# A change to a kernel

A Trainium2 kernel in Tile for eight cores. Each change is traced through the code before it is run; then its result is given, and at the end why.

## The kernel

This version passes the check below. Parts that the changes do not touch are left out, as marked.

~~~python
import concourse.bass as bass
import concourse.tile as tile
from concourse import mybir
from concourse.libnrt import get_dma_mask_from_physical, logical_to_physical_core_id
from concourse.kernels.custom_comms.mesh import tile_mesh_allgather_device
BF = mybir.dt.bfloat16
F32 = mybir.dt.float32
F16 = mybir.dt.float16
I32 = mybir.dt.int32
I16 = mybir.dt.int16
I8 = mybir.dt.int8
U32 = mybir.dt.uint32
ACT = mybir.ActivationFunctionType
ALU = mybir.AluOpType
AX = mybir.AxisListType
ET = mybir.EngineType
GROUPS = [list(range(8))]
KV = 77
SAFE = 128
def input_shard_spec():
    return {
        "x": (("core_a", "core_b"), "hbm", None),
        "ctx_768": (("core_a", "core_b"), None, None),
    }
def kernel(tc, ins, outs):
    nc = tc.nc
    out = outs[0]
    with (
        tc.sbuf_pool(name="const", bufs=1) as cp,
        tc.sbuf_pool(name="work", bufs=1) as wp,
        tc.sbuf_pool(name="rot", bufs=2) as rp,
        tc.psum_pool(name="psA", bufs=2) as pa,
        tc.psum_pool(name="psB", bufs=3) as pb,
        tc.psum_pool(name="psC", bufs=1) as pc,
    ):
        _body(tc, nc, ins, out, cp, wp, rp, pa, pb, pc)
def _body(tc, nc, ins, out, cp, wp, rp, pa, pb, pc):
    ins = {k: v[:] for k, v in ins.items()}
    V, S, G, T = nc.vector, nc.scalar, nc.gpsimd, nc.tensor
    def psA(dtype=F32, shape=None, name="psA"):
        return pa.tile(shape or [128, 2, 512], dtype, name=name, tag="A")
    def psB(dtype=F32, shape=None, name="psB"):
        return pb.tile(shape or [128, 512], dtype, name=name, tag="B")
    def psC(dtype=F32, shape=None, name="psC"):
        return pc.tile(shape or [128, 512], dtype, name=name, tag="C")
    def bg(n=4000):
        return tc.high_priority(offset=-n)
    def ct(shape, dtype, name):
        return cp.tile(shape, dtype, name=name)
    x_sb = ct([128, 4, 256], BF, "x_sb")
# ... lines 51 to 53 left out
    def wload(name, k, n, eng=nc.sync, nm=None, cols=None, tag=None):
        src = ins[name]
        p = src.shape[0] // k
        t = cp.tile([p, k, n], BF, name=nm or name, tag=tag or nm or name)
        s = src if cols is None else src[:, cols[0]:cols[1]]
        eng.dma_start(out=t[:], in_=s.rearrange("(k p) n -> p k n", p=p))
        return t
# ... lines 61 to 71 left out
    Wo0 = wload("L0_xattn_Wo", 2, 256)
    Wg = wload("L0_ffn_Wg", 2, 8)
    bb = ct([128, 3, 256], BF, "bb")
    for i, nm in enumerate(("L0_xattn_bo", "L1_xattn_b_out", "L1_ffn_b_out")):
# ... lines 76 to 78 left out
    Win = wload("L1_ffn_W_in", 2, 1024)
    Wout = wload("L1_ffn_W_out", 8, 256)
# ... lines 81 to 85 left out
    def load_experts(es):
        for e in es:
            if e % 2 == 0:
                load_experts.grp = cp.tile([128, 4, 2048], BF, name=f"mw{e}", tag=f"mw{e // 2}")
            grp = load_experts.grp
            w1 = grp[:, (e % 2) * 2, :].rearrange("p (k f) -> p k f", k=2)
            nc.sync.dma_start(out=w1, in_=ins["L0_ffn_W1"][e].rearrange("(k p) f -> p k f", p=128))
            w2 = grp[:, (e % 2) * 2 + 1, :].rearrange("p (k f) -> p k f", k=8)
            nc.sync.dma_start(out=w2, in_=ins["L0_ffn_W2"][e].rearrange("(k p) f -> p k f", p=128))
            W1.append(w1)
            W2.append(w2)
# ... lines 97 to 99 left out
    ident = ct([128, 128], BF, "ident")
    G.memset(ident[:], 0.0)
    G.affine_select(out=ident[:], in_=ident[:], compare_op=ALU.not_equal, fill=1.0, base=0,
                    pattern=[[-1, 128]], channel_multiplier=1)
    ident16 = ct([128, 128], F16, "ident16")
    G.memset(ident16[:], 0.0)
    G.affine_select(out=ident16[:], in_=ident16[:], compare_op=ALU.not_equal, fill=1.0, base=0,
                    pattern=[[-1, 128]], channel_multiplier=1)
# ... lines 108 to 115 left out
    G.affine_select(out=M0[:], in_=M0[:], compare_op=ALU.is_ge, fill=0.0, base=0,
                    pattern=[[-16, 8]], channel_multiplier=1)
    G.affine_select(out=M0[:], in_=M0[:], compare_op=ALU.is_ge, fill=0.0, base=15,
                    pattern=[[16, 8]], channel_multiplier=-1)
# ... lines 120 to 123 left out
    MV = ct([128, 10, 16], BF, "MV")
    G.memset(MV[:], 1.0)
    G.affine_select(out=MV[:], in_=MV[:], compare_op=ALU.is_ge, fill=0.0, base=0,
                    pattern=[[128, 10], [-77, 16]], channel_multiplier=1)
    G.affine_select(out=MV[:], in_=MV[:], compare_op=ALU.is_ge, fill=0.0, base=76,
                    pattern=[[-128, 10], [77, 16]], channel_multiplier=-1)
    U = ct([128, 128], BF, "U")
    G.memset(U[:], 1.0)
    G.affine_select(out=U[:], in_=U[:], compare_op=ALU.is_gt, fill=0.0, base=0,
                    pattern=[[1, 128]], channel_multiplier=-1)
# ... lines 134 to 138 left out
    G.tensor_copy(out=identf[:], in_=ident[:])
# ... lines 140 to 144 left out
    def ln_tiles(nm):
        return (wp.tile([128, 4, 6], F32, name=nm + "st"), wp.tile([128, 4, 2], F32, name=nm + "mv"),
                wp.tile([128, 4], F32, name=nm + "rs"), wp.tile([128, 4], F32, name=nm + "nm"))
    def ln_stats(src, tiles, c):
        st, mv = tiles[0:2]
        V.bn_stats(out=st[:, c, :], in_=src[:, c, :])
        V.bn_aggr(out=mv[:, c, :], in_=st[:, c, :])
    def ln_rs(tiles, lo, hi):
        st, mv, rs, nm = tiles
        S.activation(rs[:, lo:hi], mv[:, lo:hi, 1], ACT.Ln, bias=eps[:])
        S.activation(rs[:, lo:hi], rs[:, lo:hi], ACT.Exp, scale=-0.5)
        V.scalar_tensor_tensor(out=nm[:, lo:hi], in0=mv[:, lo:hi, 0], scalar=-1.0, in1=rs[:, lo:hi],
                               op0=ALU.mult, op1=ALU.mult)
    def ln_apply(src, dst, tiles, c, eng):
        st, mv, rs, nm = tiles
        if eng == "v":
            V.tensor_scalar(out=dst[:, c, :], in0=src[:, c, :], scalar1=mv[:, c, 0:1], scalar2=rs[:, c:c + 1],
                            op0=ALU.subtract, op1=ALU.mult)
        else:
            S.activation(dst[:, c, :], src[:, c, :], ACT.Identity, bias=nm[:, c:c + 1], scale=rs[:, c:c + 1])
    def groups(ns):
        out = []
        for i, n in enumerate(ns):
            if out and out[-1][2] == n:
                out[-1] = (out[-1][0], i + 1, n)
            else:
                out.append((i, i + 1, n))
        return out
    def cpy(eng, out, in_):
        if eng == "s":
            S.copy(out=out, in_=in_)
        else:
            V.tensor_copy(out=out, in_=in_)
    def transpose_half(dst, src, h, eng, bias=None):
        f16 = src.dtype == F16
        ps = psB(F16 if f16 else BF, [128, 2, 512])
        for c in range(2):
            for k in range(2):
                T.transpose(ps[:, k, c * 128:(c + 1) * 128], src[:, 2 * h + c, k * 128:(k + 1) * 128],
                            ident16[:] if f16 else ident[:])
        if bias is None:
            cpy(eng, dst[:, :, h * 256:(h + 1) * 256], ps[:, :, 0:256])
        else:
            V.tensor_scalar(out=dst[:, 0, h * 256:(h + 1) * 256], in0=ps[:, 0, 0:256], scalar1=bias[:, 0:1], scalar2=None,
                            op0=ALU.add)
            S.activation(dst[:, 1, h * 256:(h + 1) * 256], ps[:, 1, 0:256], ACT.Identity, bias=bias[:, 1:2])
    def regs(engines, src, mn, mxv):
        why = "sums of at most 512 tokens of this core"
        _, vals = nc.values_load_multi_w_load_instructions(
            src, engines=engines, min_val=mn, max_val=mxv, skip_runtime_bounds_check_because=why)
        return vals
    def flag(rec, nm):
        ok = wp.tile([128, 64], BF, name=nm + "ok")
        r2 = rec[:].rearrange("p c h -> p (c h)")
        V.tensor_scalar(out=ok[:], in0=r2, scalar1=1e-30, scalar2=None, op0=ALU.is_ge)
        V.scalar_tensor_tensor(out=ok[:], in0=r2, scalar=1e25, in1=ok[:], op0=ALU.is_le, op1=ALU.mult)
        ps = psB()
        T.matmul(ps[0:1, 0:64], lhsT=ones[:, 0:1], rhs=ok[:], start=True, stop=True)
        fl = wp.tile([1, 1], I32, name=nm + "fl")
        V.tensor_reduce(out=fl[:], in_=ps[0:1, 0:64], axis=AX.X, op=ALU.min)
        return fl
    def unsafe(fl):
        return regs([ET.PE, ET.Activation, ET.DVE], fl[0:1, 0:1], 0, 128)[0] < SAFE
    def softmax_rows(sf, halves):
        n = 16 // halves
        m = wp.tile([128, 16], F32, name="gmax")
# ... lines 211 to 217 left out
        pb_ = wp.tile([128, 1280], BF, name="gp", tag="b8a")
# ... lines 219 to 224 left out
    S.copy(out=ctxT[:], in_=psx[0:96, 0:256].rearrange("p (k c) -> p k c", k=2)[:, :, 0:KV])
    V.tensor_copy(out=cpad[:, :, 256:256 + KV], in_=psx[0:96, 0:256].rearrange("p (k c) -> p k c", k=2)[:, :, 0:KV])
# ... lines 227 to 229 left out
    V.tensor_copy(out=bT0[:], in_=psb[:, 0:8])
    bqT, bkT, bvT = bT0[:, 0:2], bT0[:, 2:4], bT0[:, 6:8]
    ln0 = ln_tiles("ln0")
    xn0 = wp.tile([128, 4, 256], F16, name="xn0", tag="u1")
    xT0 = wp.tile([128, 2, 512], F16, name="xT0", tag="u2")
# ... lines 235 to 241 left out
    for m in range(2):
        ps = psB()
        for k in range(2):
            T.matmul(ps[:, 0:KV], lhsT=Wk0[:, k, m * 128:(m + 1) * 128], rhs=ctxT[:, k, :], start=k == 0, stop=k == 1)
        kT = rp.tile([128, KV], F16, name="kT0")
        V.tensor_scalar(out=kT[:], in0=ps[:, 0:KV], scalar1=bkT[:, m:m + 1], scalar2=None, op0=ALU.add)
        (V, G)[m].tensor_tensor(out=kbd0[:, m, 0:616].rearrange("p (i c) -> p i c", c=KV),
                        in0=kT[:].unsqueeze(1).to_broadcast([128, 8, KV]),
                        in1=M0[:].unsqueeze(2).to_broadcast([128, 8, KV]), op=ALU.mult)
    qT0 = wp.tile([128, 2, 512], F16, name="qT0", tag="u3")
    for m in range(2):
        ps = psB()
# ... lines 254 to 259 left out
    PT0 = wp.tile([128, 10, 512], BF, name="PT0", tag="pt")
    for jj in range(5):
        ps = psA()
# ... lines 263 to 274 left out
        ps = psB()
# ... lines 276 to 285 left out
    tg = ct([128, 4], F32, "tg")
# ... lines 287 to 289 left out
    V.tensor_scalar(out=tg[:], in0=tg[:], scalar1=1.0, scalar2=None, op0=ALU.add)
    V.reciprocal(tg[:], tg[:])
    V.tensor_scalar(out=tg[:], in0=tg[:], scalar1=-2.0, scalar2=1.0, op0=ALU.mult, op1=ALU.add)
    xTr = wp.tile([128, 2, 512], BF, name="xTr", tag="u5")
    for k in range(2):
        ps = psC(BF, [128, 1024])
# ... lines 296 to 298 left out
    ps = psC()
# ... lines 300 to 302 left out
    wgs = ct([128, 2, 2, 8], BF, "wgs")
    V.scalar_tensor_tensor(out=wgf[:], in0=ps[:, 0:8].unsqueeze(1).to_broadcast([128, 2, 8]), scalar=-1.0 / 256.0,
                           in1=Wg[:], op0=ALU.mult, op1=ALU.add)
    V.tensor_copy(out=wgs[:, :, 0, :], in_=wgf[:])
    V.tensor_tensor(out=wgs[:, :, 1, :], in0=wgf[:], in1=wgs[:, :, 0, :], op=ALU.subtract)
    boB = ct([128, 2, 128], BF, "boB")
    V.tensor_copy(out=boB[:], in_=bT0[:, 4:6].unsqueeze(2).to_broadcast([128, 2, 128]))
    woT = ct([128, 2, 256], BF, "woT")
    ps = psC(BF, [128, 1024])
    for k in range(2):
        for m in range(2):
            T.transpose(ps[:, k * 256 + m * 128:k * 256 + (m + 1) * 128], Wo0[:, m, k * 128:(k + 1) * 128], ident[:])
    cpy("v", woT[:], ps[:, 0:512].rearrange("p (k n) -> p k n", k=2))
    ps = psC()
    for m in range(2):
        for i, (k, s) in enumerate([(0, 0), (0, 1), (1, 0), (1, 1)]):
            T.matmul(ps[:, m * 8:(m + 1) * 8], lhsT=woT[:, k, m * 128:(m + 1) * 128], rhs=wgs[:, k, s, :],
                     start=i == 0, stop=i == 3)
    for i, (k, s) in enumerate([(0, 0), (0, 1), (1, 0), (1, 1)]):
        T.matmul(ps[:, 16:24], lhsT=boB[:, k, :], rhs=wgs[:, k, s, :], start=i == 0, stop=i == 3)
    wwf = ct([128, 2, 8], F32, "wwf")
    wws = ct([128, 2, 2, 8], BF, "wws")
    V.tensor_scalar(out=wwf[:], in0=ps[:, 0:16].rearrange("p (m e) -> p m e", m=2), scalar1=tg[:, 0:1], scalar2=None,
                    op0=ALU.mult)
    V.tensor_copy(out=wws[:, :, 0, :], in_=wwf[:])
    V.tensor_tensor(out=wws[:, :, 1, :], in0=wwf[:], in1=wws[:, :, 0, :], op=ALU.subtract)
    blog = ct([128, 8], F32, "blog")
    V.tensor_scalar(out=blog[:], in0=ps[:, 16:24], scalar1=tg[:, 0:1], scalar2=None, op0=ALU.mult)
    tgb = ct([128, 3, 256], F32, "tgb")
    for i, g in enumerate((0, 1, 3)):
        G.tensor_scalar(out=tgb[:, i, :], in0=bb[:, i, :], scalar1=tg[:, g:g + 1], scalar2=None, op0=ALU.mult)
    on0 = wp.tile([128, 4, 256], F16, name="on0", tag="u4")
    oT0 = wp.tile([128, 2, 512], F16, name="oT0", tag="u6")
    x1 = wp.tile([128, 4, 256], F32, name="x1", tag="f1")
    for c in range(4):
        G.tensor_tensor(out=x1[:, c, :], in0=x_sb[:, c, :], in1=tgb[:, 0, :], op=ALU.add)
    xh1 = wp.tile([128, 4, 256], BF, name="xh1")
    ln1 = ln_tiles("ln1")
    xTs = wp.tile([128, 2, 1280], BF, name="xTs")
    G.memset(xTs[:, :, 1024:1280], 0.0)
    rec0 = wp.tile([128, 4, 16], F32, name="rec0")
    def pv0(c):
        ps = psB()
        for m in range(2):
            for j in range(5):
                h0, h1 = hr0[j]
                T.matmul(ps[:, m * 136 + h0 * 17:m * 136 + (h1 + 1) * 17], lhsT=PT0[:, m * 5 + j, c * 128:(c + 1) * 128],
                         rhs=Vbd0[:, m * 5 + j, 0:h1 - h0 + 1, :].rearrange("p i d -> p (i d)"),
                         start=m + j == 0, stop=m * 5 + j == 9, skip_group_check=True)
        pv = ps[:, 0:272].rearrange("p (h d) -> p h d", d=17)
        rec = rec0[:, c, :]
        V.reciprocal(rec, pv[:, :, 16])
        V.tensor_tensor(out=on0[:, c, :].rearrange("p (h d) -> p h d", d=16), in0=pv[:, :, 0:16],
                        in1=rec.unsqueeze(2).to_broadcast([128, 16, 16]), op=ALU.mult)
    lg = wp.tile([128, 4, 8], F32, name="lg")
    mx = wp.tile([128, 4, 8], F32, name="mx")
    ix = wp.tile([128, 4, 8], U32, name="ix")
    ixf = wp.tile([128, 4, 2], F32, name="ixf")
    oh = wp.tile([128, 2, 4, 2, 8], BF, name="oh")
    sel = wp.tile([128, 2, 4, 8], BF, name="sel")
    sp = wp.tile([128, 4, 2, 8], F32, name="sp")
    sl = wp.tile([128, 4, 2], F32, name="sl")
    tots = wp.tile([128, 2, 4, 8], F32, name="tots")
    def wo0(c):
        ps = psB()
        for k in range(2):
            T.matmul(ps[:, 0:256], lhsT=oT0[:, k, c * 128:(c + 1) * 128], rhs=Wo0[:, k, :], start=k == 0, stop=k == 1)
        V.scalar_tensor_tensor(out=x1[:, c, :], in0=ps[:, 0:256], scalar=tg[:, 0:1], in1=x1[:, c, :],
                               op0=ALU.mult, op1=ALU.add)
        ln_stats(x1, ln1, c)
    fl0 = []
    def route(flagged):
        for c in range(4):
            pv0(c)
            if flagged and c == 3:
                fl0.append(flag(rec0, "f0"))
            if c % 2:
                transpose_half(oT0, on0, c // 2, None, bvT)
        psl = psB()
        for c in range(4):
            ck = slice(c * 128, (c + 1) * 128)
            lst = [(xTr[:, k, ck], wgs[:, k, s, :]) for k in range(2) for s in range(2)]
            lst += [(oT0[:, k, ck], wws[:, k, s, :]) for k in range(2) for s in range(2)]
            for i, (l, r) in enumerate(lst):
                T.matmul(psl[:, c * 8:c * 8 + 8], lhsT=l, rhs=r, start=i == 0, stop=i == len(lst) - 1)
        V.tensor_tensor(out=lg[:], in0=psl[:, 0:32].rearrange("p (c e) -> p c e", e=8),
                        in1=blog[:].unsqueeze(1).to_broadcast([128, 4, 8]), op=ALU.add)
        for c in range(4):
            V.max(out=mx[:, c, :], in_=lg[:, c, :])
        for c in range(4):
            V.max_index(out=ix[:, c, :], in_max=mx[:, c, :], in_values=lg[:, c, :])
        V.tensor_copy(out=ixf[:], in_=ix[:, :, 0:2])
        for i, op in enumerate((ALU.is_equal, ALU.is_gt)):
            V.tensor_tensor(out=oh[:, i], in0=iota8[:].unsqueeze(1).unsqueeze(1).to_broadcast([128, 4, 2, 8]),
                            in1=ixf[:].unsqueeze(3).to_broadcast([128, 4, 2, 8]), op=op)
        V.tensor_tensor(out=sel[:], in0=oh[:, :, :, 0, :], in1=oh[:, :, :, 1, :], op=ALU.add)
        psp = psB()
        T.matmul(psp[:, 0:32], lhsT=U[:], rhs=sel[:, 0].rearrange("p c e -> p (c e)"), start=True, stop=False)
        T.matmul(psp[:, 0:32], lhsT=ones[:], rhs=sel[:, 1].rearrange("p c e -> p (c e)"), start=False, stop=True)
        T.matmul(psp[:, 32:96], lhsT=ones[:], rhs=sel[:].rearrange("p i c e -> p (i c e)"), start=True, stop=True)
        for c in range(4):
            wo0(c)
            if c % 2:
                ln_rs(ln1, c - 1, c + 1)
        V.tensor_tensor(out=sp[:], in0=oh[:, 0], in1=psp[:, 0:32].rearrange("p (c e) -> p c e", e=8).unsqueeze(2)
                        .to_broadcast([128, 4, 2, 8]), op=ALU.mult)
        V.tensor_reduce(out=sl[:], in_=sp[:], axis=AX.X, op=ALU.add)
        S.copy(out=tots[:], in_=psp[:, 32:96].rearrange("p (i c e) -> p i c e", i=2, c=4))
    route(True)
    wqT = cp.tile([128, 8, 256], BF, name="wqT", tag="wqT")
    ps = psA(BF, [128, 2048])
    for i in range(8):
        for k in range(2):
            T.transpose(ps[:, i * 256 + k * 128:i * 256 + (k + 1) * 128], Wq1[:, k, i * 128:(i + 1) * 128], ident[:])
    for hf in range(2):
        S.copy(out=wqT[:, hf * 4:(hf + 1) * 4, :], in_=ps[:, hf * 1024:(hf + 1) * 1024].rearrange("p (i d) -> p i d", i=4))
    kT1 = wp.tile([128, 8, KV], BF, name="kT1")
    ps = psA()
    for m in range(8):
        for k in range(2):
            T.matmul(ps[:, m // 4, (m % 4) * 128:(m % 4) * 128 + KV], lhsT=Wkv1[:, k, m * 128:(m + 1) * 128],
                     rhs=ctxT[:, k, :], start=k == 0, stop=k == 1)
    S.copy(out=kT1[:], in_=ps[:].rearrange("p a (i c) -> p (a i) c", i=4)[:, :, 0:KV])
    QK = ct([128, 2, 1280], BF, "QK")
    G.memset(QK[:, :, 1232:1280], 0.0)
    for k in range(2):
        for i0, n in ((0, 6), (6, 2)):
            ps = psA()
            for par in range(2):
                b = par * 64
                for i in range(n):
                    T.matmul(ps[:, par, i * KV:(i + 1) * KV], lhsT=wqT[b:b + 64, i0 + i, k * 128:(k + 1) * 128],
                             rhs=kT1[b:b + 64, i0 + i, :], start=True, stop=True)
            S.copy(out=QK[:, k, 0:1232].rearrange("p (i s c) -> p s i c", s=2, c=KV)[:, :, i0:i0 + n, :],
                   in_=ps[:, :, 0:n * KV].rearrange("p s (i c) -> p s i c", c=KV))
    Vbd1 = ct([128, 10, 3, 64], BF, "Vbd1")
# ... lines 439 to 441 left out
    for j0 in range(0, 10, 4):
        ps = psA(F32, [128, 4, 256])
        j1 = min(10, j0 + 4)
        for j in range(j0, j1):
            h0, h1 = hr[j]
            for h in range(h0, h1 + 1):
                o = 256 + 128 * j - KV * h
                for k in range(2):
                    T.matmul(ps[:, j - j0, (h - h0) * 64:(h - h0 + 1) * 64], lhsT=cpad[:, k, o:o + 128],
                             rhs=Wkv1[:, k, 1024 + h * 64:1024 + (h + 1) * 64], start=k == 0, stop=k == 1)
        for lo, hi, n in groups([hr[j][1] - hr[j][0] + 1 for j in range(j0, j1)]):
            S.copy(out=Vbd1[:, j0 + lo:j0 + hi, 0:n, :],
                   in_=ps[:, lo:hi, 0:n * 64].rearrange("p j (i d) -> p j i d", d=64))
    wiT = cp.tile([128, 8, 256], BF, name="wiT", tag="wiT")
    ps = psA(BF, [128, 2048])
    for f in range(8):
        for k in range(2):
            T.transpose(ps[:, f * 256 + k * 128:f * 256 + (k + 1) * 128], Win[:, k, f * 128:(f + 1) * 128], ident[:])
    for hf in range(2):
        S.copy(out=wiT[:, hf * 4:(hf + 1) * 4, :], in_=ps[:, hf * 1024:(hf + 1) * 1024].rearrange("p (f d) -> p f d", f=4))
    with tc.If(unsafe(fl0[0])):
        for c in range(4):
            sf = wp.tile([128, 1280], F32, name="gs", tag="b8c")
            for m in range(2):
                ps = psA()
                for a in range(2):
                    T.matmul(ps[:, a, 0:308], lhsT=qT0[:, m, c * 128:(c + 1) * 128], rhs=kbd0[:, m, a * 308:(a + 1) * 308],
                             start=True, stop=True)
                V.tensor_scalar(out=sf[:, m * 640:m * 640 + 616].rearrange("p (a n) -> p a n", a=2), in0=ps[:, :, 0:308],
                                scalar1=1e4, scalar2=-1e4, op0=ALU.min, op1=ALU.max)
            pb_ = softmax_rows(sf, 2)
            ps = psA(BF, [128, 2048])
            for j in range(10):
                T.transpose(ps[:, j * 128:(j + 1) * 128], pb_[:, j * 128:(j + 1) * 128], ident[:])
            V.tensor_copy(out=PT0[:, :, c * 128:(c + 1) * 128], in_=ps[:, 0:1280].rearrange("p (j t) -> p j t", j=10))
            V.tensor_tensor(out=x1[:, c, :], in0=x_sb[:, c, :], in1=tgb[:, 0, :], op=ALU.add)
        route(False)
    oif = wp.tile([128, 8, 8], F32, name="oif")
    oi = wp.tile([128, 72], I32, name="oi")
    cntf = wp.tile([128, 8], F32, name="cntf")
    V.tensor_copy(out=oif[:, :, 0:4], in_=tots[:, 1].rearrange("p c e -> p e c"))
    V.memset(oif[:, :, 4], 0.0)
    for c in range(3):
        V.tensor_tensor(out=oif[:, :, 5 + c], in0=oif[:, :, 4 + c], in1=tots[:, 0, c, :], op=ALU.add)
    V.tensor_tensor(out=cntf[:], in0=oif[:, :, 7], in1=tots[:, 0, 3, :], op=ALU.add)
    V.tensor_scalar(out=oi[:, 64:72], in0=cntf[:], scalar1=1.0, scalar2=None, op0=ALU.max)
    V.tensor_copy(out=oi[:, 0:64], in_=oif[:].rearrange("p e i -> p (e i)"))
    Pm = wp.tile([128, 4, 256], BF, name="Pm", tag="u1")
    for c in range(4):
        E = V
        B = rp.tile([128, 256], BF, name="PB")
        E.tensor_scalar(out=Pm[:, c, :], in0=iotas[:], scalar1=sl[:, c, 0:1], scalar2=None, op0=ALU.is_equal)
        E.tensor_scalar(out=B[:], in0=iotas[:], scalar1=sl[:, c, 1:2], scalar2=None, op0=ALU.is_equal)
        E.tensor_tensor(out=Pm[:, c, :], in0=Pm[:, c, :], in1=B[:], op=ALU.add)
    for c in range(4):
        ln_apply(x1, xh1, ln1, c, "ssss"[c])
    for c in range(4):
        ps = psB()
        for d in range(2):
            T.matmul(ps[:, d * 256:(d + 1) * 256], lhsT=xh1[:, c, d * 128:(d + 1) * 128], rhs=Pm[:, c, :],
                     start=True, stop=True)
        cpy("ssss"[c], xTs[:, :, c * 256:(c + 1) * 256], ps[:].rearrange("p (d s) -> p d s", d=2))
    with bg(1000):
        psb = psC(BF, [128, 1024])
        T.transpose(psb[:, 0:88], bst[:], ident[0:88, 0:88])
        bT = ct([128, 88], F32, "bT")
        V.tensor_copy(out=bT[:], in_=psb[:, 0:88])
    cnt_pe = regs([ET.PE], oi[0:1, 64:72], 1, 512)
    cnt_act = regs([ET.Activation], oi[0:1, 64:72], 1, 512)
    cnt_v = regs([ET.DVE], oi[0:1, 64:72], 1, 512)
    yTs = wp.tile([128, 2, 1664], BF, name="yTs", tag="pt")
    yTe = [wp.tile([128, 2, 512 + 128], BF, name=f"yTe{i}", tag=f"y{i}") for i in range(2)]
    xes = [cp.tile([128, 2, 512 + 128], BF, name=f"xe{i}", tag=("kbd0", "Vbd0")[i]) for i in range(2)]
    for t in yTe:
        G.memset(t[:], 0.0)
    hTs = {}
    def begin(e):
        sp_, sa_, sv_ = T.shape_register(e), S.shape_register(e), V.shape_register(e)
        T.move_shape([sp_], [[(1, cnt_pe[e])]])
        S.move_shape([sa_], [[(1, cnt_act[e])]])
        V.move_shape([sv_], [[(1, cnt_v[e])]])
        xe = xes[e % 2]
        off = regs([ET.Pool], oi[0:1, e * 8:e * 8 + 8], 0, 384)
        for c in range(4):
            G.tensor_copy(out=xe[:, :, bass.ds(off[4 + c], 128)], in_=xTs[:, :, bass.ds(off[c] + c * 256, 128)])
        hT = wp.tile([128, 8, 512], BF, name="hTe", tag="b8c" if e % 2 == 0 else "b8a")
        return dict(e=e, sp=sp_, sa=sa_, sv=sv_, xe=xe, hT=hT)
    def ffn1(st, f):
        e = st["e"]
        ps = psB()
        for k in range(2):
            T.matmul(ps[:].shape_from_register(st["sp"]), lhsT=W1[e][:, k, f * 128:(f + 1) * 128],
                     rhs=st["xe"][:, k, 0:512].shape_from_register(st["sp"]), start=k == 0, stop=k == 1)
        return S.activation(st["hT"][:, f, :].shape_from_register(st["sa"]), ps[:].shape_from_register(st["sa"]),
                            ACT.Gelu_apprx_tanh, bias=b1T[:, e * 8 + f:e * 8 + f + 1])
    def ffn2(st, f):
        e = st["e"]
        if f == 0:
            st["ps"] = psA()
        for d in range(2):
            T.matmul(st["ps"][:, d, :].shape_from_register(st["sp"]), lhsT=W2[e][:, f, d * 128:(d + 1) * 128],
                     rhs=st["hT"][:, f, :].shape_from_register(st["sp"]), start=f == 0, stop=f == 7)
    def finish(st):
        e, ps = st["e"], st["ps"]
        off = regs([ET.DVE], oi[0:1, e * 8:e * 8 + 8], 0, 384)
        ye = yTe[e % 2]
        for d in range(2):
            V.tensor_scalar(out=ye[:, d, 0:512].shape_from_register(st["sv"]),
                            in0=ps[:, d, :].shape_from_register(st["sv"]),
                            scalar1=b2T[:, e * 2 + d:e * 2 + d + 1], scalar2=None, op0=ALU.add)
        for c in range(4):
            V.tensor_copy(out=yTs[:, :, bass.ds(off[c] + c * 384, 128)], in_=ye[:, :, bass.ds(off[4 + c], 128)])
    b1T, b2T, binT = bT[:, 0:64], bT[:, 64:80], bT[:, 80:88]
    def row_scales(w, nm):
        am = ct([128, 8], F32, nm + "am")
        for f in range(8):
            V.tensor_reduce(out=am[:, f:f + 1], in_=w[:, f, :], axis=AX.X, op=ALU.max, apply_absolute_value=True)
        V.tensor_scalar(out=am[:], in0=am[:], scalar1=1e-8, scalar2=None, op0=ALU.max)
        sc = ct([128, 8], F32, nm + "sc")
        V.reciprocal(sc[:], am[:])
        V.tensor_scalar(out=sc[:], in0=sc[:], scalar1=127.0, scalar2=None, op0=ALU.mult)
        iv = ct([128, 8], F32, nm + "iv")
        V.tensor_scalar(out=iv[:], in0=am[:], scalar1=1.0 / 127.0, scalar2=None, op0=ALU.mult)
        return sc, iv
    wis, wii = row_scales(wiT, "wi")
    wos, woi = row_scales(Wout, "wo")
    wiq8 = ct([128, 8, 256], I8, "wiq8")
    for f in range(8):
        V.tensor_scalar(out=wiq8[:, f, :], in0=wiT[:, f, :], scalar1=wis[:, f:f + 1], scalar2=None, op0=ALU.mult)
    gt = wp.tile([128, 4, 2], F32, name="gt")
    V.tensor_tensor(out=gt[:], in0=mx[:, :, 0:2], in1=ln1[2][:].unsqueeze(2).to_broadcast([128, 4, 2]), op=ALU.mult)
    S.activation(gt[:], gt[:], ACT.Exp, scale=-1.0)
    V.tensor_scalar(out=gt[:], in0=gt[:], scalar1=1.0, scalar2=None, op0=ALU.add)
    V.reciprocal(gt[:], gt[:])
    wiq = cp.tile([128, 8, 256], BF, name="wiq", tag="wqT")
    woq8 = ct([128, 8, 256], I8, "woq8")
    woq = Wout
    WinQ = Win
    PgT = wp.tile([128, 4, 2, 128], BF, name="PgT", tag="u3")
    def aside(e):
        if e in (1, 2):
            hf = e - 1
            V.tensor_copy(out=wiq[:, hf * 4:(hf + 1) * 4, :], in_=wiq8[:, hf * 4:(hf + 1) * 4, :])
        if e in (3, 4):
            k = e - 3
            ps = psC(BF, [128, 1024])
            for f in range(8):
                T.transpose(ps[:, f * 128:(f + 1) * 128], wiq[:, f, k * 128:(k + 1) * 128], ident[:])
            for hf in range(2):
                V.tensor_copy(out=WinQ[:, k, hf * 512:(hf + 1) * 512], in_=ps[:, hf * 512:(hf + 1) * 512])
        if e in (1, 2, 5, 6):
            c = e - 1 if e < 3 else e - 3
            A = rp.tile([128, 256], BF, name="Pg")
            B = rp.tile([128, 256], BF, name="PB")
            V.tensor_scalar(out=A[:], in0=iotas[:], scalar1=sl[:, c, 0:1], scalar2=gt[:, c, 0:1], op0=ALU.is_equal, op1=ALU.mult)
            V.tensor_scalar(out=B[:], in0=iotas[:], scalar1=sl[:, c, 1:2], scalar2=gt[:, c, 1:2], op0=ALU.is_equal, op1=ALU.mult)
            V.tensor_tensor(out=A[:], in0=A[:], in1=B[:], op=ALU.add)
            ps = psC(BF, [128, 1024])
            for j in range(2):
                T.transpose(ps[:, j * 128:(j + 1) * 128], A[:, j * 128:(j + 1) * 128], ident[:])
            V.tensor_copy(out=PgT[:, c, :, :], in_=ps[:, 0:256].rearrange("p (j t) -> p j t", j=2))
        if e == 7:
            for f in range(8):
                G.tensor_tensor(out=woq8[:, f, :], in0=Wout[:, f, :], in1=wos[:, f:f + 1].to_broadcast([128, 256]), op=ALU.mult)
                G.tensor_tensor(out=woq[:, f, :], in0=woq8[:, f, :], in1=woi[:, f:f + 1].to_broadcast([128, 256]), op=ALU.mult)
    prev = None
    for e in range(9):
        cur = begin(e) if e < 8 else None
        for f in range(8):
            if cur:
# ... lines 612 to 617 left out
        prev = cur
    x2 = x1
    xn2 = wp.tile([128, 4, 256], BF, name="xn2", tag="u1")
    xT2 = wp.tile([128, 2, 512], BF, name="xT2", tag="u2")
    ln2 = ln_tiles("ln2")
    oT1 = cp.tile([128, 4, 8, 128], BF, name="oT1", tag="mw1")
    on1 = cp.tile([128, 4, 1024], BF, name="on1", tag="mw3")
    x3 = wp.tile([128, 4, 256], F32, name="x3", tag="xTs")
    rec1 = wp.tile([128, 4, 16], F32, name="rec1")
    xn3 = wp.tile([128, 4, 256], BF, name="xn3", tag="u4")
    xT3 = wp.tile([128, 2, 512], BF, name="xT3", tag="u6")
    ln3 = ln_tiles("ln3")
    am4 = wp.tile([128, 4], F32, name="am4")
    with tc.issue_after(last_gelu.ins):
        S.preload_act_table_set("natural_log_exp_and_others")
    def combine(c):
        ps = psB(BF, [128, 2, 512])
        for j in range(2):
            for d in range(2):
                T.transpose(ps[:, j, d * 128:(d + 1) * 128],
                            yTs[:, d, c * 384 + j * 128:c * 384 + (j + 1) * 128], ident[:])
        ys = rp.tile([128, 2, 256], BF, name="ys")
        cpy("svsv"[c], ys[:], ps[:, :, 0:256])
        return ys
    def combine2(c, ys):
        po = psB()
        for j in range(2):
            T.matmul(po[:, 0:256], lhsT=PgT[:, c, j, :], rhs=ys[:, j, :], start=j == 0, stop=j == 1)
        V.scalar_tensor_tensor(out=x2[:, c, :], in0=po[:, 0:256], scalar=tg[:, 2:3], in1=x1[:, c, :],
                               op0=ALU.mult, op1=ALU.add)
        ln_stats(x2, ln2, c)
    PT1s = {}
    def scores1(c):
        PT1 = rp.tile([128, 10, 128], BF, name="PT1")
        ps = psA(F32, [128, 8, 128])
        ps2 = psB()
        for j in range(10):
            o = ps[:, j, :] if j < 8 else ps2[:, (j - 8) * 128:(j - 7) * 128]
            for k in range(2):
                T.matmul(o, lhsT=QK[:, k, j * 128:(j + 1) * 128], rhs=xT2[:, k, c * 128:(c + 1) * 128],
                         start=k == 0, stop=k == 1)
        S.activation(PT1[:, 0:8, :], ps[:], ACT.Exp, scale=0.125)
        S.activation(PT1[:, 8:10, :], ps2[:, 0:256].rearrange("p (j t) -> p j t", j=2), ACT.Exp, scale=0.125)
        PT1s[c] = PT1
    def pv1(c):
        PT1 = PT1s[c]
        ps = psA()
        pd = psC()
        parts = []
        for j in range(10):
            h0, h1 = hr[j]
            for b in range(2):
                lo, hi = max(h0, 8 * b), min(h1, 8 * b + 7)
                if lo <= hi:
                    parts.append((j, b, lo, hi, h0))
        for b in range(2):
            pp = [p for p in parts if p[1] == b]
            for i, (j, _, lo, hi, h0) in enumerate(pp):
                T.matmul(ps[:, b, (lo - 8 * b) * 64:(hi + 1 - 8 * b) * 64], lhsT=PT1[:, j, :],
                         rhs=Vbd1[:, j, lo - h0:hi + 1 - h0, :].rearrange("p i d -> p (i d)"),
                         start=i == 0, stop=i == len(pp) - 1, skip_group_check=True)
        for j in range(10):
            h0, h1 = hr[j]
            T.matmul(pd[:, h0:h1 + 1], lhsT=PT1[:, j, :], rhs=MV[:, j, h0:h1 + 1],
                     start=j == 0, stop=j == 9, skip_group_check=True)
        rec = rec1[:, c, :]
        V.reciprocal(rec, pd[:, 0:16])
        V.tensor_tensor(out=on1[:, c, :].rearrange("p (h d) -> p h d", d=64),
                        in0=ps[:].rearrange("p b (h d) -> p (b h) d", d=64),
                        in1=rec.unsqueeze(2).to_broadcast([128, 16, 64]), op=ALU.mult)
    def tr1(c):
        pt = psB(BF, [128, 1024])
        for m in range(8):
            T.transpose(pt[:, m * 128:(m + 1) * 128], on1[:, c, m * 128:(m + 1) * 128], ident[:])
        S.copy(out=oT1[:, c, :, :], in_=pt[:].rearrange("p (m t) -> p m t", m=8))
    def wo1(c):
        po = psB()
        for m in range(8):
            T.matmul(po[:, 0:256], lhsT=oT1[:, c, m, :], rhs=Wo1[:, m, :], start=m == 0, stop=m == 7)
        V.scalar_tensor_tensor(out=x3[:, c, :], in0=po[:, 0:256], scalar=tg[:, 1:2], in1=x2[:, c, :],
                               op0=ALU.mult, op1=ALU.add)
        ln_stats(x3, ln3, c)
        ln_rs(ln3, c, c + 1)
        ln_apply(x3, xn3, ln3, c, "svsv"[c])
        V.tensor_reduce(out=am4[:, c:c + 1], in_=xn3[:, c, :], axis=AX.X, op=ALU.max, apply_absolute_value=True)
    ysl = [combine(0), combine(1)]
    for c in range(4):
        combine2(c, ysl[c])
        if c + 2 < 4:
            ysl.append(combine(c + 2))
    for h in range(2):
        ln_rs(ln2, 2 * h, 2 * h + 2)
        for c in (2 * h, 2 * h + 1):
            ln_apply(x2, xn2, ln2, c, "sv"[c % 2])
        transpose_half(xT2, xn2, h, "vs"[h])
    for c in range(4):
        G.tensor_tensor(out=x2[:, c, :], in0=x2[:, c, :], in1=tgb[:, 1, :], op=ALU.add)
    scores1(0)
    scores1(1)
    pv1(0)
    scores1(2)
    tr1(0)
    pv1(1)
    wo1(0)
    scores1(3)
    tr1(1)
# ... lines 724 to 731 left out
    with tc.If(unsafe(fl1)):
        for c in range(4):
            sf = wp.tile([128, 1280], F32, name="gs", tag="b8c")
            for lo, hi in ((0, 1024), (1024, 1232)):
                ps = psA()
                for a in range(lo, hi, 512):
                    n = min(512, hi - a)
# ... lines 739 to 743 left out
            pb_ = softmax_rows(sf, 1)
            ps = psA(BF, [128, 2048])
            for j in range(10):
                T.transpose(ps[:, j * 128:(j + 1) * 128], pb_[:, j * 128:(j + 1) * 128], ident[:])
            PT1 = rp.tile([128, 10, 128], BF, name="PT1")
            V.tensor_copy(out=PT1[:], in_=ps[:, 0:1280].rearrange("p (j t) -> p j t", j=10))
            PT1s[c] = PT1
            pv1(c)
            tr1(c)
            wo1(c)
    def chip_max(col, nm):
        ps = psB()
        T.transpose(ps[0:1, 0:128], col, identf[:])
        mine = wp.tile([1, 8], F32, name=nm + "mine")
        V.tensor_reduce(out=mine[:, 0:1], in_=ps[0:1, 0:128], axis=AX.X, op=ALU.max)
        V.tensor_copy(out=mine[:, 1:8], in_=mine[:, 0:1].to_broadcast([1, 7]))
        every = wp.tile([1, 8, 8], F32, name=nm + "every")
        tile_mesh_allgather_device(tc, every[:], mine[:], "R p f -> S p R f", replica_groups=GROUPS)
        gm = wp.tile([1, 1], F32, name=nm + "gm")
        V.tensor_reduce(out=gm[:], in_=every[:], axis=AX.XY, op=ALU.max)
        V.tensor_scalar(out=gm[:], in0=gm[:], scalar1=1e-8, scalar2=None, op0=ALU.max)
        ps = psB()
        T.matmul(ps[:, 0:1], lhsT=onesf[:], rhs=gm[:], start=True, stop=True)
        am = wp.tile([128, 1], F32, name=nm + "am")
        V.tensor_copy(out=am[:], in_=ps[:, 0:1])
        sc = wp.tile([128, 1], F32, name=nm + "sc")
        V.reciprocal(sc[:], am[:])
        V.tensor_scalar(out=sc[:], in0=sc[:], scalar1=32767.0, scalar2=None, op0=ALU.mult)
        iv = wp.tile([128, 1], F32, name=nm + "iv")
        V.tensor_scalar(out=iv[:], in0=am[:], scalar1=1.0 / 32767.0, scalar2=None, op0=ALU.mult)
        return sc, iv
    amc = wp.tile([128, 1], F32, name="amc")
    V.tensor_reduce(out=amc[:], in_=am4[:], axis=AX.X, op=ALU.max)
    sx, sxi = chip_max(amc[:], "cx")
    for h in range(2):
        transpose_half(xT3, xn3, h, "sv"[h])
    xq16 = wp.tile([128, 2, 512], I16, name="xq16", tag="u3")
    xq = wp.tile([128, 2, 512], BF, name="xq", tag="u5")
    for k in range(2):
        V.tensor_scalar(out=xq16[:, k, :], in0=xT3[:, k, :], scalar1=sx[:], scalar2=None, op0=ALU.mult)
        V.tensor_copy(out=xq[:, k, :], in_=xq16[:, k, :])
    gsc = wp.tile([128, 8], F32, name="gsc")
    V.tensor_scalar(out=gsc[:], in0=wii[:], scalar1=sxi[:], scalar2=None, op0=ALU.mult)
    hh = cp.tile([128, 16, 512], BF, name="hh", tag="mw2")
    hid, hq = hh[:, 0:8, :], hh[:, 8:16, :]
    hm = wp.tile([128, 8], F32, name="hm")
    for f in range(8):
        ps = psB()
        for k in range(2):
            T.matmul(ps[:], lhsT=WinQ[:, k, f * 128:(f + 1) * 128], rhs=xq[:, k, :], start=k == 0, stop=k == 1)
        S.activation(hid[:, f, :], ps[:], ACT.Gelu, bias=binT[:, f:f + 1], scale=gsc[:, f:f + 1])
        V.tensor_reduce(out=hm[:, f:f + 1], in_=hid[:, f, :], axis=AX.X, op=ALU.max, apply_absolute_value=True)
    hmc = wp.tile([128, 1], F32, name="hmc")
    V.tensor_reduce(out=hmc[:], in_=hm[:], axis=AX.X, op=ALU.max)
    sh, shi = chip_max(hmc[:], "ch")
    x3b = x3
    for c in range(4):
        G.tensor_tensor(out=x3b[:, c, :], in0=x3[:, c, :], in1=tgb[:, 2, :], op=ALU.add)
    tgh = wp.tile([128, 1], F32, name="tgh")
    V.tensor_tensor(out=tgh[:], in0=tg[:, 3:4], in1=shi[:], op=ALU.mult)
    hq16 = wp.tile([128, 8, 512], I16, name="hq16", tag="b8c")
    for c in range(4):
        ck = slice(c * 128, (c + 1) * 128)
        V.tensor_scalar(out=hq16[:, :, ck], in0=hid[:, :, ck], scalar1=sh[:], scalar2=None, op0=ALU.mult)
        cpy("vsvs"[c], hq[:, :, ck], hq16[:, :, ck])
    every = cp.tile([128, 4, 7, 256], BF, name="every", tag="mw0")
    G.memset(every[:], 0.0)
    fin = wp.tile([128, 4, 256], BF, name="fin", tag="u4")
    for c in range(4):
        ps = psB()
        for f in range(8):
            T.matmul(ps[:, 0:256], lhsT=hq[:, f, c * 128:(c + 1) * 128], rhs=woq[:, f, :], start=f == 0, stop=f == 7)
        V.scalar_tensor_tensor(out=fin[:, c, :], in0=ps[:, 0:256], scalar=tgh[:], in1=x3b[:, c, :],
                               op0=ALU.mult, op1=ALU.add)
    with tc.collective(replica_groups=GROUPS, shared_outs=[every[:]], sems=4) as cc:
        for arm in tc.SwitchCoreId([ET.Pool], n=128):
            base = arm.logical - arm.logical % 8
            dst = logical_to_physical_core_id(base, arm.node_id_4, trn_type="TRN2")
            if arm.logical != base:
                mask = get_dma_mask_from_physical(int(arm) % 128, dst % 128)
                for c in range(4):
                    cc.remote_dma(every[:, c, arm.logical - base - 1, :], fin[:, c, :], remote_sem=cc.sems[c],
                                  pid=dst % 8, routing_id=arm.pa.rid, dma_engine_mask=mask)
            else:
                cc.wait_entry_barrier(synchronizes=[every[:]])
                inc = 0
                for q in range(1, 8):
                    src = logical_to_physical_core_id(base + q, arm.node_id_4, trn_type="TRN2")
                    inc += get_dma_mask_from_physical(src % 128, dst % 128).bit_count()
                for c in range(4):
                    cc.wait_inc(cc.sems[c], inc, acquire=[every[:, c]])
    ov = out[:].rearrange("b s d -> (b s) d").rearrange("(r p c) d -> p r c d", r=8, c=4)
    for c in range(4):
        if c == 3:
            nc.scalar.dma_start(out=ov[:, 0], in_=fin[:])
        nc.sync.dma_start(out=ov[:, 1:8, c, :], in_=every[:, c])
~~~

## The check

Each version is built for the chip and then run in the instruction-level simulator with its race detector on. The run must end, and the outputs must be finite and agree with the reference within bounds. A version can fail by a data race, a semaphore race, a deadlock, NaN or inf, wrong values, a read of memory that it has not written, or a refusal by the build. The simulator fills memory that was never written with NaN and refuses most reads of bytes that still belong to an earlier tile. Tile gives a tile its slot at its first write; tiles of one tag take their slots in the order in which the code first writes them, while other ready work may be reordered; a deadlock over slots is found when the kernel is built.

## Change 1, to the kernel above

~~~diff
--- before.py
+++ after.py
@@ -329,13 +329,15 @@
     blog = ct([128, 8], F32, "blog")
     V.tensor_scalar(out=blog[:], in0=ps[:, 16:24], scalar1=tg[:, 0:1], scalar2=None, op0=ALU.mult)
     tgb = ct([128, 3, 256], F32, "tgb")
-    for i, g in enumerate((0, 1, 3)):
+    tgb0 = ct([128, 256], F16, "tgb0")
+    G.tensor_scalar(out=tgb0[:], in0=bb[:, 0, :], scalar1=tg[:, 0:1], scalar2=None, op0=ALU.mult)
+    for i, g in ((1, 1), (2, 3)):
         G.tensor_scalar(out=tgb[:, i, :], in0=bb[:, i, :], scalar1=tg[:, g:g + 1], scalar2=None, op0=ALU.mult)
     on0 = wp.tile([128, 4, 256], F16, name="on0", tag="u4")
     oT0 = wp.tile([128, 2, 512], F16, name="oT0", tag="u6")
     x1 = wp.tile([128, 4, 256], F32, name="x1", tag="f1")
-    for c in range(4):
-        G.tensor_tensor(out=x1[:, c, :], in0=x_sb[:, c, :], in1=tgb[:, 0, :], op=ALU.add)
+    wos0 = wp.tile([128, 2, 256], F16, name="wos0")
+    G.tensor_scalar(out=wos0[:], in0=Wo0[:], scalar1=tg[:, 0:1], scalar2=None, op0=ALU.mult)
     xh1 = wp.tile([128, 4, 256], BF, name="xh1")
     ln1 = ln_tiles("ln1")
     xTs = wp.tile([128, 2, 1280], BF, name="xTs")
@@ -363,13 +365,15 @@
     sp = wp.tile([128, 4, 2, 8], F32, name="sp")
     sl = wp.tile([128, 4, 2], F32, name="sl")
     tots = wp.tile([128, 2, 4, 8], F32, name="tots")
+    x1p = []
     def wo0(c):
-        ps = psB()
+        ps = x1p[c // 2][:, c % 2 * 256:c % 2 * 256 + 256]
+        T.matmul(ps, lhsT=ident[:], rhs=x_sb[:, c, :], start=True, stop=False)
+        T.matmul(ps, lhsT=ident[:], rhs=tgb0[:], start=False, stop=False)
         for k in range(2):
-            T.matmul(ps[:, 0:256], lhsT=oT0[:, k, c * 128:(c + 1) * 128], rhs=Wo0[:, k, :], start=k == 0, stop=k == 1)
-        V.scalar_tensor_tensor(out=x1[:, c, :], in0=ps[:, 0:256], scalar=tg[:, 0:1], in1=x1[:, c, :],
-                               op0=ALU.mult, op1=ALU.add)
-        ln_stats(x1, ln1, c)
+            T.matmul(ps, lhsT=oT0[:, k, c * 128:(c + 1) * 128], rhs=wos0[:, k, :], start=False, stop=k == 1)
+        V.bn_stats(out=ln1[0][:, c, :], in_=ps)
+        V.bn_aggr(out=ln1[1][:, c, :], in_=ln1[0][:, c, :])
     fl0 = []
     def route(flagged):
         for c in range(4):
@@ -385,6 +389,8 @@
             lst += [(oT0[:, k, ck], wws[:, k, s, :]) for k in range(2) for s in range(2)]
             for i, (l, r) in enumerate(lst):
                 T.matmul(psl[:, c * 8:c * 8 + 8], lhsT=l, rhs=r, start=i == 0, stop=i == len(lst) - 1)
+        if flagged:
+            x1p.extend([psB(name="x1p0"), psB(name="x1p1")])
         V.tensor_tensor(out=lg[:], in0=psl[:, 0:32].rearrange("p (c e) -> p c e", e=8),
                         in1=blog[:].unsqueeze(1).to_broadcast([128, 4, 8]), op=ALU.add)
         for c in range(4):
@@ -452,13 +458,6 @@
         for lo, hi, n in groups([hr[j][1] - hr[j][0] + 1 for j in range(j0, j1)]):
             S.copy(out=Vbd1[:, j0 + lo:j0 + hi, 0:n, :],
                    in_=ps[:, lo:hi, 0:n * 64].rearrange("p j (i d) -> p j i d", d=64))
-    wiT = cp.tile([128, 8, 256], BF, name="wiT", tag="wiT")
-    ps = psA(BF, [128, 2048])
-    for f in range(8):
-        for k in range(2):
-            T.transpose(ps[:, f * 256 + k * 128:f * 256 + (k + 1) * 128], Win[:, k, f * 128:(f + 1) * 128], ident[:])
-    for hf in range(2):
-        S.copy(out=wiT[:, hf * 4:(hf + 1) * 4, :], in_=ps[:, hf * 1024:(hf + 1) * 1024].rearrange("p (f d) -> p f d", f=4))
     with tc.If(unsafe(fl0[0])):
         for c in range(4):
             sf = wp.tile([128, 1280], F32, name="gs", tag="b8c")
@@ -474,8 +473,13 @@
             for j in range(10):
                 T.transpose(ps[:, j * 128:(j + 1) * 128], pb_[:, j * 128:(j + 1) * 128], ident[:])
             V.tensor_copy(out=PT0[:, :, c * 128:(c + 1) * 128], in_=ps[:, 0:1280].rearrange("p (j t) -> p j t", j=10))
-            V.tensor_tensor(out=x1[:, c, :], in0=x_sb[:, c, :], in1=tgb[:, 0, :], op=ALU.add)
         route(False)
+    gt = wp.tile([128, 4, 2], F32, name="gt")
+    V.tensor_tensor(out=gt[:], in0=mx[:, :, 0:2], in1=ln1[2][:].unsqueeze(2).to_broadcast([128, 4, 2]), op=ALU.mult)
+    S.activation(gt[:], gt[:], ACT.Exp, scale=-1.0)
+    S.preload_act_table_set("gelu_apprx_tanh_and_others")
+    V.tensor_scalar(out=gt[:], in0=gt[:], scalar1=1.0, scalar2=None, op0=ALU.add)
+    V.reciprocal(gt[:], gt[:])
     oif = wp.tile([128, 8, 8], F32, name="oif")
     oi = wp.tile([128, 72], I32, name="oi")
     cntf = wp.tile([128, 8], F32, name="cntf")
@@ -494,13 +498,17 @@
         E.tensor_scalar(out=B[:], in0=iotas[:], scalar1=sl[:, c, 1:2], scalar2=None, op0=ALU.is_equal)
         E.tensor_tensor(out=Pm[:, c, :], in0=Pm[:, c, :], in1=B[:], op=ALU.add)
     for c in range(4):
-        ln_apply(x1, xh1, ln1, c, "ssss"[c])
-    for c in range(4):
-        ps = psB()
-        for d in range(2):
-            T.matmul(ps[:, d * 256:(d + 1) * 256], lhsT=xh1[:, c, d * 128:(d + 1) * 128], rhs=Pm[:, c, :],
-                     start=True, stop=True)
-        cpy("ssss"[c], xTs[:, :, c * 256:(c + 1) * 256], ps[:].rearrange("p (d s) -> p d s", d=2))
+        S.activation(xh1[:, c, :], x1p[c // 2][:, c % 2 * 256:c % 2 * 256 + 256], ACT.Identity, bias=ln1[3][:, c:c + 1],
+                     scale=ln1[2][:, c:c + 1])
+    for h in range(2):
+        ps = psA()
+        for c in (2 * h, 2 * h + 1):
+            for d in range(2):
+                T.matmul(ps[:, c % 2, d * 256:(d + 1) * 256], lhsT=xh1[:, c, d * 128:(d + 1) * 128], rhs=Pm[:, c, :],
+                         start=True, stop=True)
+            cpy("ssvv"[c], xTs[:, :, c * 256:(c + 1) * 256], ps[:, c % 2, :].rearrange("p (d s) -> p d s", d=2))
+    for h in range(2):
+        cpy("sv"[h], x1[:, 2 * h:2 * h + 2, :], x1p[h][:].rearrange("p (c d) -> p c d", c=2))
     with bg(1000):
         psb = psC(BF, [128, 1024])
         T.transpose(psb[:, 0:88], bst[:], ident[0:88, 0:88])
@@ -521,9 +529,9 @@
         S.move_shape([sa_], [[(1, cnt_act[e])]])
         V.move_shape([sv_], [[(1, cnt_v[e])]])
         xe = xes[e % 2]
-        off = regs([ET.Pool], oi[0:1, e * 8:e * 8 + 8], 0, 384)
-        for c in range(4):
-            G.tensor_copy(out=xe[:, :, bass.ds(off[4 + c], 128)], in_=xTs[:, :, bass.ds(off[c] + c * 256, 128)])
+        off = regs([ET.Pool if e else ET.DVE], oi[0:1, e * 8:e * 8 + 8], 0, 384)
+        for c in range(4):
+            (G if e else V).tensor_copy(out=xe[:, :, bass.ds(off[4 + c], 128)], in_=xTs[:, :, bass.ds(off[c] + c * 256, 128)])
         hT = wp.tile([128, 8, 512], BF, name="hTe", tag="b8c" if e % 2 == 0 else "b8a")
         return dict(e=e, sp=sp_, sa=sa_, sv=sv_, xe=xe, hT=hT)
     def ffn1(st, f):
@@ -552,45 +560,55 @@
         for c in range(4):
             V.tensor_copy(out=yTs[:, :, bass.ds(off[c] + c * 384, 128)], in_=ye[:, :, bass.ds(off[4 + c], 128)])
     b1T, b2T, binT = bT[:, 0:64], bT[:, 64:80], bT[:, 80:88]
-    def row_scales(w, nm):
-        am = ct([128, 8], F32, nm + "am")
-        for f in range(8):
-            V.tensor_reduce(out=am[:, f:f + 1], in_=w[:, f, :], axis=AX.X, op=ALU.max, apply_absolute_value=True)
-        V.tensor_scalar(out=am[:], in0=am[:], scalar1=1e-8, scalar2=None, op0=ALU.max)
-        sc = ct([128, 8], F32, nm + "sc")
-        V.reciprocal(sc[:], am[:])
-        V.tensor_scalar(out=sc[:], in0=sc[:], scalar1=127.0, scalar2=None, op0=ALU.mult)
-        iv = ct([128, 8], F32, nm + "iv")
-        V.tensor_scalar(out=iv[:], in0=am[:], scalar1=1.0 / 127.0, scalar2=None, op0=ALU.mult)
-        return sc, iv
-    wis, wii = row_scales(wiT, "wi")
-    wos, woi = row_scales(Wout, "wo")
+    def scale_tiles(nm):
+        return ct([128, 8], F32, nm + "sc"), ct([128, 8], F32, nm + "iv")
+    def scales(sc, iv):
+        V.tensor_scalar(out=iv, in0=iv, scalar1=1e-8, scalar2=None, op0=ALU.max)
+        V.reciprocal(sc, iv)
+        V.tensor_scalar(out=sc, in0=sc, scalar1=127.0, scalar2=None, op0=ALU.mult)
+        V.tensor_scalar(out=iv, in0=iv, scalar1=1.0 / 127.0, scalar2=None, op0=ALU.mult)
+    wos, woi = scale_tiles("wo")
+    wis, wii = scale_tiles("wi")
     wiq8 = ct([128, 8, 256], I8, "wiq8")
-    for f in range(8):
-        V.tensor_scalar(out=wiq8[:, f, :], in0=wiT[:, f, :], scalar1=wis[:, f:f + 1], scalar2=None, op0=ALU.mult)
-    gt = wp.tile([128, 4, 2], F32, name="gt")
-    V.tensor_tensor(out=gt[:], in0=mx[:, :, 0:2], in1=ln1[2][:].unsqueeze(2).to_broadcast([128, 4, 2]), op=ALU.mult)
-    S.activation(gt[:], gt[:], ACT.Exp, scale=-1.0)
-    V.tensor_scalar(out=gt[:], in0=gt[:], scalar1=1.0, scalar2=None, op0=ALU.add)
-    V.reciprocal(gt[:], gt[:])
+    def wi_part(hf):
+        ps = psC(BF, [128, 4, 256])
+        fs = slice(hf * 4, (hf + 1) * 4)
+        for f in range(4):
+            for k in range(2):
+                T.transpose(ps[:, f, k * 128:(k + 1) * 128], Win[:, k, (hf * 4 + f) * 128:(hf * 4 + f + 1) * 128], ident[:])
+        for f in range(4):
+            V.tensor_reduce(out=wii[:, hf * 4 + f:hf * 4 + f + 1], in_=ps[:, f, :], axis=AX.X, op=ALU.max,
+                            apply_absolute_value=True)
+        scales(wis[:, fs], wii[:, fs])
+        for f in range(4):
+            V.tensor_scalar(out=wiq8[:, hf * 4 + f, :], in0=ps[:, f, :], scalar1=wis[:, hf * 4 + f:hf * 4 + f + 1],
+                            scalar2=None, op0=ALU.mult)
+    def wo_part(hf):
+        fs = slice(hf * 4, (hf + 1) * 4)
+        for f in range(hf * 4, hf * 4 + 4):
+            V.tensor_reduce(out=woi[:, f:f + 1], in_=Wout[:, f, :], axis=AX.X, op=ALU.max, apply_absolute_value=True)
+        scales(wos[:, fs], woi[:, fs])
     wiq = cp.tile([128, 8, 256], BF, name="wiq", tag="wqT")
     woq8 = ct([128, 8, 256], I8, "woq8")
     woq = Wout
     WinQ = Win
     PgT = wp.tile([128, 4, 2, 128], BF, name="PgT", tag="u3")
     def aside(e):
-        if e in (1, 2):
-            hf = e - 1
+        if e in (0, 2):
+            wi_part(e // 2)
+        if e in (1, 3):
+            wo_part(e // 2)
+            hf = e // 2
             V.tensor_copy(out=wiq[:, hf * 4:(hf + 1) * 4, :], in_=wiq8[:, hf * 4:(hf + 1) * 4, :])
-        if e in (3, 4):
-            k = e - 3
+        if e in (4, 5):
+            k = e - 4
             ps = psC(BF, [128, 1024])
             for f in range(8):
                 T.transpose(ps[:, f * 128:(f + 1) * 128], wiq[:, f, k * 128:(k + 1) * 128], ident[:])
             for hf in range(2):
                 V.tensor_copy(out=WinQ[:, k, hf * 512:(hf + 1) * 512], in_=ps[:, hf * 512:(hf + 1) * 512])
-        if e in (1, 2, 5, 6):
-            c = e - 1 if e < 3 else e - 3
+        if e in (4, 5, 6, 7):
+            c = e - 4
             A = rp.tile([128, 256], BF, name="Pg")
             B = rp.tile([128, 256], BF, name="PB")
             V.tensor_scalar(out=A[:], in0=iotas[:], scalar1=sl[:, c, 0:1], scalar2=gt[:, c, 0:1], op0=ALU.is_equal, op1=ALU.mult)
@@ -751,6 +769,7 @@
             pv1(c)
             tr1(c)
             wo1(c)
+    S.preload_act_table_set("gelu_and_others")
     def chip_max(col, nm):
         ps = psB()
         T.transpose(ps[0:1, 0:128], col, identf[:])
@@ -807,7 +826,6 @@
         V.tensor_scalar(out=hq16[:, :, ck], in0=hid[:, :, ck], scalar1=sh[:], scalar2=None, op0=ALU.mult)
         cpy("vsvs"[c], hq[:, :, ck], hq16[:, :, ck])
     every = cp.tile([128, 4, 7, 256], BF, name="every", tag="mw0")
-    G.memset(every[:], 0.0)
     fin = wp.tile([128, 4, 256], BF, name="fin", tag="u4")
     for c in range(4):
         ps = psB()
~~~

### Trace

1. Hunks in order.
 - `tgb[:, 0, :]` is replaced by a new F16 tile `tgb0`. The Pool writes of `x1` go, and a new F16 tile `wos0` holds `Wo0` times `tg`.
 - `wo0` accumulates into `x1p[c // 2]`, two tiles of tag B, and takes statistics from PSUM.
 - `route` makes the two tiles when `flagged`.
 - `wiT` and its transposes go. The `x1` refill inside the If goes.
 - `gt` moves up, with an added table preload.
 - `xh1` is read from `x1p`, the gather moves to tag A, and `x1` is copied from `x1p`.
 - `begin(0)` copies on Vector with DVE registers.
 - `row_scales` is split into `wi_part` and `wo_part`, and `aside` is renumbered.
 - `gelu_and_others` is preloaded before `chip_max`.
 - `G.memset(every[:], 0.0)` is removed; that tile has tag `mw0`.

2. Slots of tag B (three banks). First writes in `route(True)` run `psl`, `psp`, `x1p0`, `x1p1`, because the `psB(name="x1p0")` calls claim nothing until `wo0`. With `psl` in slot 0, `psp` in 1 and `x1p0` in 2, `x1p1` needs slot 0, freed by the `lg` add. That add waits for no later tile. Afterwards two slots stay held and one rotates. In `route(False)`, `pv0`, `transpose_half`, `psl` and `psp` are open one after another, each evacuated before the next is needed. The gather now uses `psA()`, so it does not ask for B. The printed lines show no slot cycle; `softmax_rows` is partly left out.

3. Could the second half of an `x1p` bank spoil the first? For c=0 the columns are 0:256 and the starts run True, False, False, False. For c=1 the columns are 256:512 and start=True clears the bits of the whole bank, as the Trainium skill's PSUM page says, but not the data. Group c=0 has had its last matmul by then, TensorE keeping issue order in the bank. c=2 and c=3 repeat this in `x1p1`. The DVE statistics read of c=0 against the PE write of c=1 is a same-bank pair of two engines within one tensor, which Tile serializes. This closes on `start=False, stop=k == 1` ending each group before the next `start=True`.

4. Operands and value. The sum is x + tgb0 + oT0·(tg·Wo0), the old expression with the scale folded in. `wos0` is [128, 2, 256] in SBUF with a per-partition scalar, legal on Pool. F16 beside BF was already multiplied in the old line (`oT0` with `Wo0`). No printed line reads `tgb[:, 0, :]` any more; the remaining readers take 1 and 2. `woT` still transposes the unscaled `Wo0`, so routing logits are unchanged.

5. After the If, `xh1` reads 256 columns per c, and `x1` is filled with h=0 as chunks 0,1 and h=1 as chunks 2,3 by `rearrange("p (c d) -> p c d", c=2)`. `combine2` is the first later reader of `x1`. In the unsafe branch `route(False)` restarts every group with start=True, so the removed refill is not missed.

6. `gt` needs `mx` and `ln1[2]`, both written by `route` above the new position. The preloads alter the active table. An Exp or Ln scheduled after one costs another load.

7. `begin(0)`: is the window copy the same on Vector? Sources reach at most 384+768+128 = 1280, the width of `xTs`, and destinations at most 384+128 = 512 of 640. The four writes overlap and stay in order c=0..3 on one engine. `off` is loaded for `ET.DVE`, the engine that uses it. Source and destination are different tiles, so a two-port mode cannot overlap them.

8. `wi_part(0)`: the `psC` tile is 4×256×2 = 2048 bytes, one bank. Eight BF transposes of even, aligned width fill it, and DVE then reads bf16 PSUM into F32 and I8 in SBUF, which is allowed. The `wiq` halves are copied at e=1 (f 0..3) and e=3 (f 4..7), each after its `wi_part` at e=0 and e=2. `WinQ`, which is `Win`, is overwritten at e=4 and 5, after the last transpose of `Win` at e=2. `PgT` gets c = 0..3 at e = 4..7. `wos` is complete at e=3, before e=7 uses it. The call of `aside` is in left-out lines, so whether e=0 reaches it is not visible and nothing is rested on it.

9. The removed memset. Who writes `every` before `in_=every[:, c]` is read?
 - Core 0, the `base` arm: seven peers send `every[:, c, arm.logical - base - 1, :]`, slots 0..6, for c=0..3, and `cc.wait_inc(cc.sems[c], inc, acquire=[every[:, c]])` covers them. All 28 blocks are written.
 - Core 1: its arm runs only `cc.remote_dma(every[:, c, 0, :], fin[:, c, :], ...)` with `pid=dst % 8`, so those bytes land on core 0. Core 7 does the same with slot 6. No peer targets cores 1..7, since `dst` is always derived from `base`.
 - The output loop stands outside the switch. On all eight cores `nc.sync.dma_start(out=ov[:, 1:8, c, :], in_=every[:, c])` reads all seven slots for c=0..3.

10. What lies in those bytes on cores 1..7? The tile is `tag="mw0"`, 4×7×256×2 = 14336 bytes per partition, in the slot of expert group `mw0`, [128, 4, 2048] BF = 16384 bytes, filled by the W1 and W2 loads of experts 0 and 1. Before the change, `G.memset(every[:], 0.0)` wrote the whole new tile on every core. Could `shared_outs=[every[:]]` count as a local write? It declares the destination and moves no data into cores 1..7. The output DMA there therefore reads bytes last written as expert weights, still belonging to the earlier tile. The check refuses exactly that read.

11. On core 0 the memset also took the slot early. There `cc.wait_entry_barrier(synchronizes=[every[:]])` still stands in the arm, and no separate race shows on the printed lines.

12. Weighing. The held tag B banks, the shared-bank groups and the reordered quantization trace through cleanly on the printed lines. The output read of `every` on cores 1..7 has no local writer on any schedule, and it stands first. The remaining doubt is whether the collective's declaration passes ownership of the tile without a write. The forecast is a refused read of stale tile data at the final output DMA.

Verdict before the run: it reads memory that it has not written, or goes out of bounds (chance of passing: 35 in 100).

### Result

The version read memory that it had not written, or went out of bounds.

~~~text
concourse.bass_interp.WorkerFailure: Worker process crashed during simulation: 2 (exit code 1), 3 (exit code 1), 4 (exit code 1), 5 (exit code 1), 6 (exit code 1), 8 (exit code 1)
Worker 2 raised RuntimeError: Attempt to read data for sbuf tensor every_2996 (id: 205) accessed memory that's potentially conflicting with
- mw0_150 (line 89, id: 21)
(The other workers' errors are in this exception's `raised`, and on stderr.)
~~~

## Trying a fix

Steps 9 and 10 found this fault. The refused tensor `every_2996` is the `every` tile, and `mw0_150`, from line 89 of the message, is the expert-weight tile holding its `mw0` slot. A repair is to write all seven slots locally, which the removed memset did.

~~~diff
--- before.py
+++ after.py
@@ -827,4 +827,5 @@
         cpy("vsvs"[c], hq[:, :, ck], hq16[:, :, ck])
     every = cp.tile([128, 4, 7, 256], BF, name="every", tag="mw0")
+    G.memset(every[:], 0.0)
     fin = wp.tile([128, 4, 256], BF, name="fin", tag="u4")
     for c in range(4):
~~~

The memset writes 14336 bytes per partition on every core, so the final output DMA reads bytes owned by `every` on the seven cores that receive nothing. It stands before the collective, whose entry barrier names `every`, as in the passing kernel, and takes no new space. The remaining risk is a second fault hidden by the crash: wrong values from the F16 `tgb0` and `wos0`, or from `aside(0)` never being called in left-out lines. Both look unlikely. Chance of passing: 88 in 100.

The patched version was refused by the build.

~~~text
(TensorTensor: I-2064)Source Kernel "test_kernel:timed_kernel"File "kernel.py",line 623 [ERROR] [NCC_EBIR028] Integer TensorTensor operation mult requires matching dtypes for all operands, got in0=bfloat16 in1=float32 out=int8 - All operands of an integer TensorTensor operation on Pool must have the same dtype. Shift operations are the exception where in1 (shift amount) must be uint32.
~~~

### A second try, on top of the first

The message no longer names `every`, but being a build refusal it does not itself show that the read is cured; that cause stands, and another fault, hidden until now, shows. The refused instruction is a Pool multiply with in0 bfloat16, in1 float32 and out int8. Only `G.tensor_tensor(out=woq8[:, f, :], in0=Wout[:, f, :], in1=wos...)` in `aside` has those types, and line 623 fits it. Neither change 1 nor the first patch wrote that line. The product needs a form outside the Pool rule. `V.tensor_scalar` with a pointer scalar already writes `wiq8` from bfloat16, so it is used here. The next line mixes int8 `woq8` with float32 `woi` on Pool and gets the same form.

~~~diff
--- before.py
+++ after.py
@@ -621,6 +621,6 @@
         if e == 7:
             for f in range(8):
-                G.tensor_tensor(out=woq8[:, f, :], in0=Wout[:, f, :], in1=wos[:, f:f + 1].to_broadcast([128, 256]), op=ALU.mult)
-                G.tensor_tensor(out=woq[:, f, :], in0=woq8[:, f, :], in1=woi[:, f:f + 1].to_broadcast([128, 256]), op=ALU.mult)
+                V.tensor_scalar(out=woq8[:, f, :], in0=Wout[:, f, :], scalar1=wos[:, f:f + 1], scalar2=None, op0=ALU.mult)
+                V.tensor_scalar(out=woq[:, f, :], in0=woq8[:, f, :], scalar1=woi[:, f:f + 1], scalar2=None, op0=ALU.mult)
     prev = None
     for e in range(9):
~~~

Neither patched line is a Pool TensorTensor any more, and both keep their operands, one scale per partition and the int8 rounding step between them. Tile orders the in-place rewrite of `Wout` after its read and before the last matmuls. No tile or byte of space is added. The risk is another integer operation in left-out lines that the build would refuse next, or wrong values from the F16 tiles of the change. Chance of passing: 82 in 100.

The patched version passed the check.

The pass, not run on a chip, confirms that both patches together meet the check; the memset alone was refused by the build before the simulator could test it, and the second hunk was not run without the first. The memset cures the stale read and gives up the change's removal of it. The second patch moves two Pool multiplies to Vector. "another fault, hidden until now" goes too far: the passing kernel has that same `woq8` line, and no run shows why it was refused here.

## Why change 1 failed

The deciding rule is the checker's, given in the check and the first message: most reads of bytes that still belong to an earlier tile are refused, this output DMA's among them. Before the change, the one `G.memset(every[:], 0.0)` gave each byte a writer under the new name on each core, including those that no send reaches.

The second rule is the build's, given in its message: the operands of an integer TensorTensor on Pool must share one dtype, shifts excepted. The `woq8` multiply breaks it as worded, yet stands unchanged in the kernel that passes, so the rule names what was refused and not why it was refused only then. The multiply by `woi` was not named in a message; its move is a precaution.

On a chip (not run) the stale read would put finite weight bytes in those cores' `out`, where the passing version puts zeros. Since zeros pass there, those values likely do not matter, so for this read only the checker objects.

The trace in hindsight. The forecast of the trace was right. Step 9 decided it by listing who writes `every` on each core, and step 10 by naming the old owner of the slot; both hold. Step 11 rests on a guess about when the slot was taken and what the entry barrier holds; no run tests it alone. The end of step 8 is wrong to say that nothing rests on the unseen `aside` call: no other printed line calls `wi_part(0)`, which has to write its half of `wiq8` before the `wiq` copy at e=1. The pass of the patched version bears out that `aside(0)` runs. The first result settles step 12's doubt: declaring `every` in the collective does not pass ownership on the peer cores. The trace did not foresee the build's refusal of the `woq8` multiply, and neither did the first try; with that line also in the passing kernel, the change gave no printed reason to expect it.

To carry over. When a change removes a memset of a tile that remote sends fill, check on each core that every byte of the tile which that core later reads is still written there, by a send that reaches the core or by a local write.
